# A change to a kernel

A Trainium2 kernel in Tile. Each change is traced through the code before it is run; then its result is given, and at the end why.

## The inputs

From the reference program:

~~~python
kernel_name = 'mk_conv_seq_d2_conv_nhwc64_677f05'
~~~

The reference program's inputs, by name, type and shape:

~~~text
x: float32 [4, 256, 256, 64]
L0_conv_g1: float32 [64]
L0_conv_b1: float32 [64]
L0_conv_g2: float32 [64]
L0_conv_b2: float32 [64]
L0_conv_w_te: float32 [64, 128]
L0_conv_b_te: float32 [128]
L0_conv_w_fc: float32 [256, 256]
L0_conv_b_fc: float32 [256]
L0_conv_w_tp: float32 [128, 64]
L0_conv_b_tp: float32 [64]
L0_conv_w_fe: float32 [64, 128]
L0_conv_b_fe: float32 [128]
L0_conv_w_dw: float32 [3, 3, 1, 128]
L0_conv_b_dw: float32 [128]
L0_conv_w_fp: float32 [128, 64]
L0_conv_b_fp: float32 [64]
L1_conv_w_real: float32 [64, 128, 128]
L1_conv_w_imag: float32 [64, 128, 128]
~~~

## The kernel

This version passes the check below. Parts that the changes do not touch are left out, as marked.

~~~python
from contextlib import ExitStack
from itertools import zip_longest
import numpy as np
import concourse.bass as bass
import concourse.tile as tile
from concourse import mybir
# ... lines 7 to 12 stand in the diff
PSUM = bass.MemoryType.PSUM
DRAM = bass.MemoryType.DRAM
P = 128
N = 256
C = 64
HID = 128
KERNEL = 25
EPS = 1e-3
NPOS = float(N * N)
def _tables():
    n = np.arange(N)
# ... lines 24 to 29 stand in the diff
    ihr = cos[kh, :P] / NPOS
# ... lines 31 to 36 stand in the diff
        for s in range(t - left, t - left + KERNEL):
            avg[t, min(max(s, 0), N - 1)] += 1.0 / KERNEL
    rest = np.eye(N) - avg
# ... lines 40 to 54 stand in the diff
    plain = np.ones((P, 2))
    for par in range(2):
        xre[: P // 2, par] = cos[quarter, par::2]
        xre[P // 2 :, par] = sin[quarter, par::2]
        xre[P // 2, par] = (cos, sin)[par][P // 2, par::2]
        plain[P // 2 + 1 - par :, par] = 0.0
    xim = xre * np.where(plain == 1.0, 1.0, -1.0)[:, :, None]
    xre, xim = xre.reshape(P, -1), xim.reshape(P, -1)
    bc = np.zeros((P, 2, P // 2))
    bs = np.zeros((P, 2, P // 2))
    for par in range(2):
# ... lines 66 to 69 left out
    parts = {
# ... lines 71 to 75 left out
        "bc": bc.reshape(P, -1),
        "bs": bs.reshape(P, -1),
        "ihr": ihr,
        "ihi": ihi,
        "edge": edge,
        "f1": np.concatenate([fr, fi], axis=1),
# ... lines 82 to 88 stand in the diff
        cols[name] = (at, at + m.shape[1])
        at += m.shape[1]
    return np.concatenate(list(parts.values()), axis=1).astype(np.float32), cols
_TABLES, _COLS = _tables()
_L0_END = _COLS["ihi"][1]
_L1_START = _COLS["edge"][1]
@with_exitstack
def conv_seq_kernel(ctx: ExitStack, tc: tile.TileContext, a: dict, tables: bass.AP, out: bass.AP):
    nc = tc.nc
# ... lines 98 to 104 stand in the diff
    def bank(name):
        return psum.tile([P, 512], F32, tag="bank", name=name)
    def column(ap):
        return ap.rearrange("(p o) -> p o", o=1)
    def row(ap):
        return ap.rearrange("(o n) -> o n", o=1)
    def const(shape, name):
        return consts.tile(shape, F32, tag=name, name=name)
    SW, CG = 16, 8
    x2_d = spill1.tile([B, N, C // CG, N // SW, CG, SW], F32, tag="x2_d", name="x2_d")
    tab = const([P, _L0_END], "tab")
    def table(name):
        return tab[:, _COLS[name][0] : _COLS[name][1]]
    halves = lambda name: table(name).rearrange("p (k n) -> p k n", k=2)
    dh, xre, xim = halves("dh"), halves("xre"), halves("xim")
    plain, turned = table("plain"), table("turned")
    bc, bs = halves("bc"), halves("bs")
# ... lines 122 to 129 stand in the diff
    v_dc = const([P, 1], "v_dc")
    w_tp = const([P, C], "w_tp")
    nw_tp = const([P, C], "nw_tp")
# ... lines 133 to 143 stand in the diff
            if j not in state:
# ... lines 145 to 151 stand in the diff
        def square(j):
            n = src(j).shape[1]
            squares[j] = shared.tile([P, n, C], F32, tag="sq", name=f"sq_{name(j)}")
            nc.scalar.activation(squares[j], src(j), AF.Square)
# ... lines 156 to 173 stand in the diff
        n = src.shape[1]
        nc.gpsimd.tensor_tensor(dst, src, rstd.unsqueeze(2).to_broadcast([P, n, C]), ALU.mult)
    def prepare(prep):
        def load(shape, name, src):
            t = prep.tile(shape, F32, tag=name, name=name)
            nc.sync.dma_start(t, src)
            return t
        w_te = load([C, HID], "w_te", a["w_te"])
        g1 = load([C, 1], "g1", column(a["g1"]))
        b1 = load([C, 1], "b1", column(a["b1"]))
        b_te = load([HID, 1], "b_te", column(a["b_te"]))
# ... lines 185 to 190 left out
        w_fe = prep.tile([P, HID], F32, tag="w_fe", name="w_fe")
        g2 = prep.tile([P, 1], F32, tag="g2", name="g2")
        for par in range(2):
            nc.sync.dma_start(w_fe[par * C : (par + 1) * C], a["w_fe"])
            nc.sync.dma_start(g2[par * C : (par + 1) * C], column(a["g2"]))
        b2 = load([C, 1], "b2", column(a["b2"]))
        b_fe = load([HID, 1], "b_fe", column(a["b_fe"]))
        b_dw = load([HID, 1], "b_dw", column(a["b_dw"]))
        taps = a["w_dw"].rearrange("y x i o -> (y x i) o")
        w_dw = load([9, HID], "w_dw", taps)
        w_dwb = load(
# ... lines 202 to 208 stand in the diff
        for lo in (0, C):
            dst = centre[lo : lo + C, lo : lo + C]
            nc.vector.tensor_scalar(dst, dst, -(float(C) ** -0.5), None, ALU.add)
        w_teg = prep.tile([C, HID], F32, tag="w_teg", name="w_teg")
        nc.vector.tensor_scalar(w_teg, w_te, g1, None, ALU.mult)
        ps = bank("ps_teT")
        nc.tensor.matmul(ps[:, :C], w_teg, centre[:C, :C], start=True, stop=True)
        w_tegT = prep.tile([HID, C], F32, tag="w_tegT", name="w_tegT")
        nc.vector.tensor_copy(w_tegT, ps[:, :C])
        yield
        ps = bank("ps_wp")
        for k in range(2):
            nc.tensor.matmul(
                ps[k * C : (k + 1) * C, : 2 * HID], w_tegT, w_fc[:, k, :], start=True, stop=True
            )
        nc.vector.tensor_copy(wp, ps[:, : 2 * HID])
        ps = bank("ps_dc")
        nc.tensor.matmul(ps[:, 0:1], w_te, b1, start=True, stop=True)
        nc.vector.tensor_scalar(v_dc, ps[:, 0:1], b_te, NPOS, ALU.add, ALU.mult)
        nc.vector.tensor_scalar(nw_tp, w_tp, -1.0, None, ALU.mult)
        nc.vector.tensor_scalar(b_tp, b_tp, 2.0 * NPOS, None, ALU.mult)
        nc.vector.memset(at_dc, 1.0)
        yield
        w_feg = prep.tile([P, HID], F32, tag="w_feg", name="w_feg")
        nc.vector.tensor_scalar(w_feg, w_fe, g2, None, ALU.mult)
        ps = bank("ps_feg")
# ... lines 235 to 252 stand in the diff
            (wc_main[0:C, 1], 0, 0),
            (wc_main[C:P, 1], C, 1),
            (wc_half[0:C], 0, 2),
            (wc_half[C:P], C, 0),
        ):
# ... lines 258 to 264 stand in the diff
        yield
        ps = bank("ps_b9")
        nc.tensor.matmul(
            ps[0:9, :HID], b2.to_broadcast([C, 9]), w_fe[0:C], start=True, stop=True
        )
        b9 = prep.tile([9, HID], F32, tag="b9", name="b9")
        nc.vector.tensor_tensor(b9, b_fe9, ps[0:9, :HID], ALU.add)
        r_edge = prep.tile([9, HID], F32, tag="r_edge", name="r_edge")
        nc.vector.scalar_tensor_tensor(r_edge, b9, -1.0, w_dw, ALU.mult, ALU.mult)
        ps = bank("ps_ec")
# ... lines 275 to 282 stand in the diff
        nc.vector.tensor_reduce(sum9, ps[:, 0:9], AX.X, ALU.add)
        ps = bank("ps_bfe")
        nc.tensor.matmul(ps[:, 0:1], w_fe[0:C], b2, start=True, stop=True)
        bp = prep.tile([P, 1], F32, tag="bp", name="bp")
        nc.vector.tensor_scalar(bp, ps[:, 0:1], b_fe, sum9, ALU.add, ALU.mult)
        nc.vector.tensor_tensor(b_conv, bp, b_dw, ALU.add)
    y_ds, u_ds = {}, {}
    def forward_h(pool):
        WH = 2
        NCH = P // 2 // WH
        flat = lambda t: t.rearrange("p t f w c -> p (t f w) c")
        chunks, rstd, sums, pss, yts, out = ({} for _ in range(6))
        def load(j):
            b, q = divmod(j, NCH)
            w0 = q * WH
            xt = pool.tile([P, 2, 4, WH, C], F32, tag="xt", name=f"xt_{j}", bufs=3)
            cols = lambda at, n: x[b, :, at : at + n, :].rearrange("(t p) w c -> p t w c", p=P)
            for f in range(2):
                nc.sync.dma_start(xt[:, :, 2 * f], cols(f * P + w0, WH))
                if q == 0:
                    nc.sync.dma_start(xt[:, :, 2 * f + 1, 0:1], cols(f * P + P - 1, 1))
                    nc.sync.dma_start(xt[:, :, 2 * f + 1, 1:2], cols(f * P + P // 2, 1))
                else:
                    nc.sync.dma_start(xt[:, :, 2 * f + 1], cols(f * P + P - w0 - 1, WH))
            chunks[j] = xt
        stats = statistics(pool, rstd, lambda j: flat(chunks[j]), str)
        def scaled(j):
            xt = flat(chunks[j])
            scale(xt, xt, rstd.pop(j))
# ... lines 312 to 322 left out
        def quarters(j):
            xt, xb = chunks[j], sums[j]
            one, two = xb[:, :, :, 0], xb[:, :, :, 1, ::-1]
            new = [xt[:, :, 0:4:3], xt[:, :, 1:3]]
            if j % NCH == 0:
                nc.vector.tensor_copy(xt[:, :, 0:4:2, 0], one[:, :, :, 0])
                nc.vector.tensor_copy(xt[:, :, 1:4:2, 0], two[:, :, :, 0])
                one, two = one[:, :, :, 1], two[:, :, :, 1]
                new = [v[:, :, :, 1] for v in new]
# ... lines 332 to 349 left out
        def evict(j, m):
# ... lines 351 to 354 left out
            dst = yt[:, :, :, :, m, :]
# ... lines 356 to 367 left out
            for par in range(2):
                rows = y_ds[b][:, par * P : (par + 1) * P].rearrange("k (f r) m c -> k f r m c", f=2)
# ... lines 370 to 374 left out
        def part(f, i):
            return lambda j: f(j, i)
        both = (("fh", halves_h), ("y", transform), ("yt", evict))
# ... lines 378 to 385 left out
    def spectral(pool):
# ... lines 387 to 400 left out
        def begin(j):
            yb = groups[j]
            blocks = [(yb, k) for k in range(KG)]
            if j % NG == 0:
                yr = pool.tile([P, 2, 2, 2 * C], F32, tag="yr", name=f"yr_{j}", bufs=1)
                for r in range(2):
                    for part, mask in enumerate((plain, turned)):
                        at = ((r + part) % 2) * C
# ... lines 409 to 425 left out
        def transform_w(pr):
# ... lines 427 to 429 left out
            ps = bank(f"ps_x_{pr['n']}")
            for j, (blk, k) in enumerate(blocks):
                for t in range(2):
                    for r, tb in enumerate((xre, xim)):
# ... lines 434 to 442 left out
            if pr["last"] and pr["g"] + 1 < B * NG:
                begin(pr["g"] + 1)
        def spectrum(pr):
            xs = pool.tile([P, 2, N], F32, tag="xs", name=f"xs_{pr['n']}")
            pr["xs"] = xs.rearrange("p j n -> p (j n)")[:, : pr["nf"]]
            nc.scalar.copy(pr["xs"], pr.pop("x"))
        def mix(pr, half):
            nf, rhs = pr["nf"], pr["xs"]
            cols = slice(half * HID, (half + 1) * HID)
            pss = [bank(f"ps_p_{pr['n']}_{half}_{r}") for r in range(2)]
            for r, ps in enumerate(pss):
                rows = slice(r * C, (r + 1) * C)
                nc.tensor.matmul(
                    ps[:, :nf],
                    wp[rows, cols],
                    rhs[rows],
                    start=True,
                    stop=r == 1 or not pr["special"],
                )
            if pr["special"]:
                nc.tensor.matmul(pss[0][:, 0:1], w_fc[:, 0, cols], v_dc, start=False, stop=True)
            pr["re", half], pr["im", half] = (ps[:, :nf] for ps in pss)
        def second(pr, half):
            gt = pool.tile([P, 2, 512], F32, tag=f"g{half}", name=f"g_{pr['n']}_{half}")
            pr["gt", half] = gt[:, :, : pr["nf"]]
            nc.scalar.copy(pr["gt", half][:, 1], pr.pop(("im", half)))
        def both(pr, half):
            gt, re = pr["gt", half], pr.pop(("re", half))
            for i, op in enumerate((ALU.add, ALU.subtract)):
                nc.vector.tensor_tensor(gt[:, i], re, gt[:, 1], op)
        def activate(pr, half):
            g = pr["gt", half]
            nc.scalar.activation(g, g, AF.Gelu, bias=b_fc[:, half : half + 1])
        def fold(pr, half):
            g = pr["gt", half]
            op = (ALU.add, ALU.subtract)[half]
            nc.gpsimd.tensor_tensor(g[:, 0], g[:, 0], g[:, 1], op)
        def project(pr):
            dr, di = (pr.pop(("gt", half))[:, 0] for half in range(2))
            ps = bank(f"ps_z_{pr['n']}")
            if pr["special"]:
                nf = N
                first = slice(0, N), slice(N, 2 * N)
                parts = (
# ... lines 487 to 529 left out
        for j in range(0, B * NG, 2):
            at = (max(i for i, pr in enumerate(prs) if pr["g"] == j + 1) + 3) // 2
            steps[at], steps[at + 1], ended[at + 2] = (j, 0), (j, 1), j
        half_sums, parts = {}, {}
        def back_w(n):
# ... lines 535 to 537 left out
            pss = [bank(f"ps_u_{j}_{par}_{i}") for i in range(2)]
# ... lines 539 to 558 left out
        def combine_w(n):
# ... lines 560 to 566 left out
            dst = ut.rearrange("p k q r c -> p r q k c")
# ... lines 568 to 578 left out
        def finish_w(n):
            flat = lambda t: t.rearrange("p k q r c -> p (k q r c)")
            if n in ended:
                j = ended[n]
                even, sums = half_sums.pop(j)
# ... lines 584 to 587 left out
            if n in steps and steps[n][1]:
# ... lines 589 to 594 left out
                even, odd = half_sums[j]
                nc.vector.tensor_tensor(flat(odd), flat(even), flat(odd), ALU.add)
                spill_w(j, 0, odd)
        def part(f, half):
            return lambda i: f(prs[i], half)
        pairs = {
# ... lines 601 to 607 left out
        by_half = {"m": mix, "gc": second, "b": both, "g": activate, "p": fold}
        ops = {k: lambda i, f=f: f(prs[i]) for k, f in pairs.items()}
        ops |= {f"{k}{h}": part(f, h) for k, f in by_half.items() for h in range(2)}
        ops |= {"u": back_w, "us": sines, "uc": combine_w, "uf": finish_w}
        return load_group, begin, ops
# ... lines 613 to 620 stand in the diff
        fixed, firsts = {}, {}
        quarters = ((0, 0, False), (1, 1, True), (1, 0, False), (0, 1, True))
        def load_u(j):
# ... lines 624 to 630 stand in the diff
                nc.sync.dma_start(uc, src[:, lo : lo + W])
            elif down:
                nc.sync.dma_start(uc[:, : W - 1], src[:, P // 2 + 1 - W :])
                nc.sync.dma_start(uc[:, W - 1], fixed[b][:, quarter - 1])
            else:
                nc.sync.dma_start(uc[:, 1:], src[:, 1:W])
                nc.sync.dma_start(uc[:, 0], fixed[b][:, quarter - 1])
            if q == 0:
                firsts[j] = pool.tile([P, 2, C], F32, tag="first", name=f"first_{b}", bufs=1)
                nc.sync.dma_start(firsts[j], u_ds[b][0][:, 1, 0])
        def first_column(j):
            if j[1] == 0:
                col = ucs[j][:, 0]
                nc.vector.tensor_tensor(col, col, firsts.pop(j)[:, ::-1], ALU.add)
        def load_columns(j):
            b, q = j
            if q == 0:
                raw = firsts[b] = pool.tile([P, 4, 2, C], F32, tag="raw", name=f"raw_{b}", bufs=1)
                for i in range(2):
                    nc.sync.dma_start(raw[:, 2 * i : 2 * i + 2], u_ds[b][i][:, :, 0])
        def other_columns(j):
# ... lines 652 to 654 left out
            raw = firsts.pop(b)
# ... lines 656 to 658 left out
            tt = nc.vector.tensor_tensor
            total, diff = t[:, 2], t[:, 3]
            tt(t[:, 0], raw[:, 0], swapped(raw[:, 1]), ALU.subtract)
            tt(t[:, 1], raw[:, 2], swapped(raw[:, 3]), ALU.subtract)
            tt(raw[:, 1], raw[:, 2], swapped(raw[:, 3]), ALU.add)
            tt(total, t[:, 0], t[:, 1], ALU.add)
            tt(diff, t[:, 0], t[:, 1], ALU.subtract)
            tt(raw[:, 0, 0], diff[:, 1], total[:, 0], ALU.subtract)
            tt(raw[:, 0, 1], diff[:, 0], total[:, 1], ALU.add)
            nc.vector.scalar_tensor_tensor(
                raw[:, 2, 0], total[:, 0], -1.0, diff[:, 1], ALU.mult, ALU.subtract
            )
            tt(raw[:, 2, 1], total[:, 1], diff[:, 0], ALU.subtract)
            nc.sync.dma_start(fixed[b], raw[:, 0:3])
# ... lines 673 to 681 stand in the diff
            pss = [bank(f"ps_s_{name(j)}_{i}") for i in range(2)]
            for r, tb in enumerate((ihr, ihi)):
                for i in range(2):
                    nc.tensor.matmul(
                        pss[i],
                        tb[i * C : (i + 1) * C],
                        uc[i * C : (i + 1) * C, ::-1, 1 - r, :]
                        if down
                        else uc[i * C : (i + 1) * C, :, r, :],
# ... lines 691 to 693 left out
            left["s", j] = [ps.rearrange("p (w c) -> p w c", c=C) for ps in pss]
        def residual_even(j):
            x1, se = x1s[j], left["s", j][0]
            nc.vector.tensor_tensor(
                x1, x1, se.unsqueeze(1).to_broadcast([P, 2, W, C]), ALU.add
            )
        def residual_odd(j):
            x1, so = x1s[j], left.pop(("s", j))[1]
            for t, op in enumerate((ALU.add, ALU.subtract)):
                nc.vector.tensor_tensor(x1[:, t], x1[:, t], so, op)
        stats = statistics(pool, rstd, lambda j: rows(x1s[j]), name)
# ... lines 705 to 813 stand in the diff
            for par in range(2):
# ... lines 815 to 828 stand in the diff
            ps = bank(f"ps_ft_{name(j)}_{half}")
            pv = left["f", j, half] = ps.rearrange("p (t w c) -> p t w c", t=2, c=C)
            for t in range(2):
                for i in range(2):
                    nc.tensor.transpose(
                        pv[:, t, 2 * i : 2 * i + 2, :].rearrange("p w c -> p (w c)"),
                        fs[:, i, t],
                        ident,
                    )
        def store(j, half):
            b, q = j
# ... lines 840 to 846 stand in the diff
                    st[:, t, :, w0 : w0 + 4].rearrange("p c w -> p w c"),
                    x1s[j][:, t, 4 * half : 4 * half + 4, :],
                    pv[:, t],
                    ALU.add,
                )
            stores[b, s] = count + 1, st
            if count + 1 == SW // 4:
                for t in range(2):
                    nc.sync.dma_start(
                        x2_d[b, t * P : (t + 1) * P, :, s].rearrange("p g c w -> p g (c w)"),
                        st[:, t].rearrange("p (g c) w -> p g (c w)", c=CG),
                    )
        def part(f, *args):
            return lambda j: f(j, *args)
        def when(f, is_first):
            return lambda j: f(j) if (j[1] == 0) == is_first else None
        ops = {
# ... lines 864 to 869 left out
            "cc": other_columns,
            "s": back_h,
            "r0": residual_even,
            "r1": residual_odd,
            **dict(zip(("cq", "cr", "cR", "cm", "cM", "cp"), stats)),
            "cx": scaled,
            "gm": part(products, FIRST),
            "gh": part(products_beside, FIRST),
# ... lines 878 to 883 stand in the diff
            "tt": channels,
            "T": row_sums,
            "gc_": evict_first,
            "cf": combine_first,
            "ce": combine_rest,
            "a": activate,
            "o": finish,
            "fs": finished,
            "ft": turn,
            "st": store,
        }
        ops |= {f"{k}{i}": part(f, i) for k, f in by_half.items() for i in range(2)}
        return ops
    m_d = spill1.tile([C, P, 2, N], F32, tag="m_d", name="m_d")
    def matrices(pool):
        t1 = pool.tile([P, tables.shape[1] - _L1_START], F32, tag="t1", name="t1", bufs=1)
        nc.sync.dma_start(t1, tables[:, _L1_START:])
        def table1(name):
            return t1[:, _COLS[name][0] - _L1_START : _COLS[name][1] - _L1_START]
        f1, f2, icr, ici = (table1(k) for k in ("f1", "f2", "icr", "ici"))
        avgT = table1("avgT")
        CG = 4
        w = {}
        def load(c):
            for k, name in enumerate(("w_real", "w_imag")):
                w[c, k] = pool.tile([P, CG, P], F32, tag=f"w{k}", name=f"w{k}_{c}", bufs=3)
                nc.sync.dma_start(w[c, k], a[name][c : c + CG].rearrange("c m k -> m c k"))
        pss, vss = {}, {}
        def first(c):
# ... lines 913 to 967 left out
    CM, CO = 2, 2
# ... lines 969 to 982 left out
    def layer1(c, b0, mts, xc, pool):
        nf = BH * N
        oc = None
        for i in range(CG):
            if i % CO == 0:
                oc = pool.tile([P, 2, BH, CO, N], F32, tag="oc", name=f"oc_{c + i}_{b0}", bufs=2)
            for to in range(2):
# ... lines 990 to 998 left out
                dst = oc[:, to, :, i % CO, :]
                src = ps[:, :nf].rearrange("p (b n) -> p b n", n=N)
                bias = b_fp[:, c + i : c + i + 1]
# ... lines 1002 to 1005 left out
            if i % CO == CO - 1:
                at = c + i + 1 - CO
                for to in range(2):
                    for b in range(BH):
                        nc.scalar.dma_start(
                            out[b0 + b, to * P : (to + 1) * P, at : at + CO, :], oc[:, to, b]
# ... lines 1012 to 1018 left out
    chunk_at, at = {}, 0
    for b in range(B):
        at = max(at, S0 + opened(b) + 2)
        for q in range(COLS):
            chunk_at[at] = (b, q)
            at += 1
    END = at + 4
    FOLLOWS = """
        fq fl | fr fl | fR fr | fm fq | fM fm fR | fp fM | fx fp | fa fx y0:-1 y1:-1 | fb fa
        fh0 fb | fh1 fb | y0 fh0 fh1 | y1 fh0 fh1 | yt0 y0 | yt1 y1
        xs x m0:-2 m1:-2 | m0 xs | m1 xs | gc0 m0 z:-2 | gc1 m1 z:-2 | b0 gc0 | b1 gc1 | g0 b0 | g1 b1
# ... lines 1030 to 1037 stand in the diff
    def numbered(text):
        return [(w.split(":")[0], int(w.split(":")[1]) if ":" in w else 0) for w in text.split()]
    follows = {}
    for line in FOLLOWS.replace("\n", "|").split("|"):
        if line.strip():
            (op, _), *names = numbered(line)
            follows[op] = names
# ... lines 1045 to 1051 stand in the diff
    """)
    FIRST = numbered("""
        v mm:-4 mt:-4 mm:-2 y1:-2 fq fl:1 vc fr yt1:-2 y0:-2 fm fR mm fM v:1 fq:1 fa:-1 v:2 fb:-1 fp
        fh1:-1 fm:1 fh0:-1 mt:-2 yt0:-2 fr:1 y1:-1 fR:1 y0:-1 fx mt fM:1 fa fb fp:1 fh0 fl:2 fh1
        fx:1 vc:2 vc:1 yt0:-1 yt1:-1
    """)
    SPECTRUM = numbered("""
        hv hm fr m0:-1 x g1:-1 xs p1:-1 ht gc0:-1 x:1 fq hc m0 z:-2 b0:-1 y1:-2 xs:1 fm gc0 m1 fR
        zs:-2 g0:-1 gc1 w:-2 fx:-1 fl:1 y0:-2 fM zt:-2 b0 p0:-1 fp z:-1 fa:-1 fb:-1 yt1:-2 fh1:-1 u
        b1 yt0:-2 zs:-1 us fh0:-1 uc m1:1 w:-1 g0 gc1:1 b1:1 p0 zt:-1 g1 p1 uf
        UL:1 XL:1
    """)
    PAIRS = set("x xs m0 m1 gc0 gc1 b0 b1 g0 g1 p0 p1 z zs w zt".split())
    BACK = {"u", "us", "uc", "uf"}
    MATRICES = {"v", "vc", "mm", "mt"}
    HALF_MATRICES = {"hv": 0, "hc": 0, "hm": 1, "ht": 1}
    BETWEEN = [
        numbered("fl:1 fq fr fR"), numbered("fm fM fp"), numbered("fa:-1 fb:-1 fh0:-1 fh1:-1"),
# ... lines 1070 to 1101 left out
        for op, at in names:
# ... lines 1103 to 1111 left out
        for i, (op, at) in enumerate(FIRST):
# ... lines 1113 to 1115 left out
    with in_order, ExitStack() as right:
        with (
            tc.tile_pool(name="fwd", bufs=2, side="left") as fwd,
            tc.tile_pool(name="mix", bufs=2, side="left") as mixing,
        ):
# ... lines 1121 to 1124 left out
            with ExitStack() as early:
                pool = early.enter_context(tc.tile_pool(name="matrices", bufs=2, side="right"))
                prep = early.enter_context(tc.tile_pool(name="prep", bufs=1, side="right"))
# ... lines 1128 to 1156 left out
        with tc.tile_pool(name="seq", bufs=1, side="left", reuse_waits="tile") as seq:
# ... lines 1158 to 1162 left out
            with tc.tile_pool(name="seq2", bufs=1, side="right", reuse_waits="tile") as seq2:
# ... lines 1164 to 1182 left out
def kernel(**inputs):
# ... lines 1184 to 1195 left out
    tables = nc.dram_tensor("in_tables_dram", _TABLES.shape, F32, kind="ExternalInput").ap()
# ... lines 1197 to 1202 left out
~~~

## The check

Each version is built for the chip and then run in the instruction-level simulator with its race detector on. The run must end, and the outputs must be finite and agree with the reference within bounds. A version can fail by a data race, a semaphore race, a deadlock, NaN or inf, wrong values, a read of memory that it has not written, or a refusal by the build. The simulator fills memory that was never written with NaN and refuses most reads of bytes that still belong to an earlier tile. Tile gives a tile its slot at its first write; tiles of one tag take their slots in the order in which the code first writes them, while other ready work may be reordered; a deadlock over slots is found when the kernel is built.

## Change 1, to the kernel above

~~~diff
--- before.py
+++ after.py
@@ -7,6 +7,7 @@
 from concourse.masks import make_identity
 from concourse._compat import with_exitstack
 F32 = mybir.dt.float32
+I32 = mybir.dt.int32
 AF = mybir.ActivationFunctionType
 ALU = mybir.AluOpType
 AX = mybir.AxisListType
@@ -24,6 +25,8 @@
     ang = 2.0 * np.pi * (np.outer(n, n) % N) / N
     cos, sin = np.cos(ang), np.sin(ang)
     fold = lambda m: m.reshape(2, P, -1).transpose(1, 0, 2).reshape(P, -1)
+    by_four = np.arange(P).reshape(-1, 4).T.reshape(-1)
+    both_halves = np.concatenate([by_four, P + by_four])
     kh = np.concatenate([np.arange(0, P, 2), np.arange(1, P, 2)])
     dh = np.concatenate([cos[:P, kh], -sin[:P, kh]], axis=1)
     dh[:, P] = cos[:P, P]
@@ -31,6 +34,7 @@
     ihi = -sin[kh, :P] / NPOS
     ihr[0] *= 0.5
     ihi[0] = 0.5 * cos[P, :P] / NPOS
+    ihr, ihi = ihr[:, by_four], ihi[:, by_four]
     left = KERNEL - 1 - (KERNEL - 1) // 2
     avg = np.zeros((N, N))
     for t in range(N):
@@ -40,15 +44,17 @@
     fr, fi = cos[:P] @ rest, -sin[:P] @ rest
     icr, ici = 2.0 * cos[:P] / N, -2.0 * sin[:P] / N
     icr[0] *= 0.5
+    fr, fi = fr[:, both_halves], fi[:, both_halves]
     taps = np.arange(9)
     dy, dx = taps // 3, taps % 3
     off_h = np.zeros((9, N))
     off_h[dy == 0, 0] = 1.0
     off_h[dy == 2, N - 1] = 1.0
-    first = np.maximum(off_h, (dx == 0)[:, None])
-    last = np.maximum(off_h, (dx == 2)[:, None])
-    rows = off_h[:, [0, N - 1] * 4]
-    edge = np.zeros((P, 2 * N + 8))
+    planes = np.arange(N).reshape(-1, 4).T.reshape(-1)
+    first = ((1.0 - off_h) * (dx == 0)[:, None])[:, planes]
+    last = ((1.0 - off_h) * (dx == 2)[:, None])[:, planes]
+    rows = off_h[:, [0, N - 1]]
+    edge = np.zeros((P, 2 * N + 2))
     edge[:9] = np.concatenate([first, last, rows], axis=1)
     quarter = np.arange(P // 2)
     xre = np.zeros((P, 2, P))
@@ -82,7 +88,7 @@
         "f2": np.concatenate([-fi, fr], axis=1),
         "icr": icr,
         "ici": ici,
-        "avgT": fold(avg.T),
+        "avgT": fold(avg.T[both_halves]),
     }
     cols, at = {}, 0
     for name, m in parts.items():
@@ -98,7 +104,7 @@
     x = a["x"]
     B = x.shape[0]
     consts = ctx.enter_context(tc.tile_pool(name="consts", bufs=1))
-    psum = ctx.enter_context(tc.tile_pool(name="psum", bufs=8, space=PSUM))
+    psum = ctx.enter_context(tc.tile_pool(name="psum", bufs=6, space=PSUM))
     shared = ctx.enter_context(tc.tile_pool(name="shared", bufs=1))
     spill = ctx.enter_context(tc.tile_pool(name="spill", bufs=3, space=DRAM))
     spill1 = ctx.enter_context(tc.tile_pool(name="spill1", bufs=1, space=DRAM))
@@ -122,8 +128,6 @@
     ihr, ihi = table("ihr"), table("ihi")
     ident = const([P, P], "ident")
     make_identity(nc, ident)
-    minus_half = const([P, 1], "minus_half")
-    nc.vector.memset(minus_half, -0.5)
     wp = const([P, 2 * HID], "wp")
     b_fc = const([P, 2], "b_fc")
     w_fc = const([P, 2, 2 * HID], "w_fc")
@@ -133,11 +137,11 @@
     b_tp = const([1, C], "b_tp")
     at_dc = const([1, 1], "at_dc")
     w_fp = const([P, C], "w_fp")
-    wc_main = const([P, 2, 4, HID], "wc_main")
-    wc_half = const([P, 4, HID], "wc_half")
+    wc_main = const([P, 2, 6, HID], "wc_main")
+    wc_half = const([P, 6, HID], "wc_half")
     b_conv = const([P, 1], "b_conv")
     edge_cols = const([P, 2, N], "edge_cols")
-    edge_rows = const([P, 4, 2], "edge_rows")
+    edge_rows = const([P, 2], "edge_rows")
     def statistics(pool, index, src, name):
         state = {}
         def get(j):
@@ -145,7 +149,7 @@
                 n = src(j).shape[1]
                 state[j] = [
                     pool.tile([P, n], F32, tag=tag, name=f"{tag}_{name(j)}", bufs=bufs)
-                    for tag, bufs in (("total", 2), ("squares", 2), ("var", 3))
+                    for tag, bufs in (("total", 2), ("squares", 2), ("var", 3), ("seed", 3))
                 ]
             return state[j]
         squares = {}
@@ -156,18 +160,32 @@
         def add(j):
             nc.vector.tensor_reduce(get(j)[0], src(j), AX.X, ALU.add)
         def less_mean(j):
-            total, _, var = get(j)
+            total, _, var, _ = get(j)
             nc.vector.scalar_tensor_tensor(var, total, -1.0 / C, total, ALU.mult, ALU.mult)
         def add_squares(j):
             nc.vector.tensor_reduce(get(j)[1], squares.pop(j), AX.X, ALU.add)
         def variance(j):
-            _, total, var = get(j)
+            _, total, var, seed = get(j)
             nc.vector.scalar_tensor_tensor(var, var, C * EPS, total, ALU.add, ALU.add)
+            nc.vector.tensor_scalar(
+                seed.bitcast(I32), var.bitcast(I32), -0.5, float(0x5F3759DF), ALU.mult, ALU.add
+            )
         def root(j):
-            var = state.pop(j)[2]
+            _, _, var, seed = state.pop(j)
             n = var.shape[1]
             rstd = pool.tile([P, n], F32, tag="rstd", name=f"rstd_{name(j)}")
-            nc.gpsimd.tensor_tensor(rstd, var, minus_half.to_broadcast([P, n]), ALU.pow)
+            t = pool.tile([P, 2, n], F32, tag="newton", name=f"newton_{name(j)}", bufs=1)
+            tt, ts = nc.gpsimd.tensor_tensor, nc.gpsimd.tensor_scalar
+            tt(t[:, 0], seed, seed, ALU.mult)
+            tt(t[:, 0], t[:, 0], var, ALU.mult)
+            ts(t[:, 0], t[:, 0], -0.5, 1.5, ALU.mult, ALU.add)
+            tt(rstd, t[:, 0], seed, ALU.mult)
+            tt(t[:, 0], rstd, rstd, ALU.mult)
+            tt(t[:, 0], t[:, 0], var, ALU.mult)
+            ts(t[:, 1], t[:, 0], 0.375, -1.25, ALU.mult, ALU.add)
+            tt(t[:, 1], t[:, 1], t[:, 0], ALU.mult)
+            ts(t[:, 1], t[:, 1], 1.875, None, ALU.add)
+            tt(rstd, t[:, 1], rstd, ALU.mult)
             index[j] = rstd
         return square, add, less_mean, add_squares, variance, root
     def scale(src, dst, rstd):
@@ -202,7 +220,7 @@
             [P, 9, HID], "w_dwb", row(taps.rearrange("k o -> (k o)")).to_broadcast([P, 9 * HID])
         )
         b_fe9 = load([9, HID], "b_fe9", row(a["b_fe"]).to_broadcast([9, HID]))
-        edge = load([9, 2 * N + 8], "edge", tables[0:9, _L0_END:_L1_START])
+        edge = load([9, 2 * N + 2], "edge", tables[0:9, _L0_END:_L1_START])
         yield
         centre = prep.tile([P, P], F32, tag="centre", name="centre")
         nc.vector.tensor_scalar(centre, ident, float(C) ** 0.5, None, ALU.mult)
@@ -235,18 +253,28 @@
         nc.tensor.matmul(ps[:, :HID], centre, w_feg, start=True, stop=True)
         nc.vector.tensor_copy(w_feg, ps[:, :HID])
         yield
-        w_dwh = prep.tile([P, 3, 4, HID], F32, tag="w_dwh", name="w_dwh")
+        w_dwh = prep.tile([P, 3, 6, HID], F32, tag="w_dwh", name="w_dwh")
         tap = lambda dy: w_dwb.rearrange("p (y x) o -> p y x o", x=3)[:, dy]
-        nc.vector.tensor_copy(w_dwh[:, :, 0], tap(0))
-        nc.vector.tensor_copy(w_dwh[:, :, 3], tap(2))
+        nc.vector.tensor_scalar(w_dwh[:, :, 0], tap(0), 0.25, None, ALU.mult)
+        nc.vector.tensor_scalar(w_dwh[:, :, 5], tap(2), -1.0, None, ALU.mult)
         w_mid = prep.tile([P, 3, HID], F32, tag="w_mid", name="w_mid")
         w_sum = prep.tile([P, 3, HID], F32, tag="w_sum", name="w_sum")
         yield
-        nc.vector.tensor_scalar(w_mid, tap(1), 0.5, None, ALU.mult)
+        nc.vector.tensor_scalar(w_mid, tap(1), 1.0 / 6.0, None, ALU.mult)
         nc.vector.tensor_tensor(w_sum, tap(0), tap(2), ALU.add)
         yield
-        for k, op in ((1, ALU.add), (2, ALU.subtract)):
-            nc.vector.scalar_tensor_tensor(w_dwh[:, :, k], w_sum, 0.5, w_mid, ALU.mult, op)
+        for k, op in ((1, ALU.subtract), (2, ALU.add)):
+            nc.vector.scalar_tensor_tensor(
+                w_dwh[:, :, k], w_sum, -1.0 / 6.0, w_mid, ALU.mult, op
+            )
+        yield
+        nc.vector.tensor_scalar(w_sum, tap(2), 1.0 / 6.0, None, ALU.mult)
+        nc.vector.scalar_tensor_tensor(w_sum, tap(0), 1.0 / 24.0, w_sum, ALU.mult, ALU.add)
+        yield
+        for k, half in ((3, 0.5), (4, -0.5)):
+            nc.vector.scalar_tensor_tensor(
+                w_dwh[:, :, k], w_mid, half, w_sum, ALU.mult, ALU.add
+            )
         for dst, lo, dx in (
             (wc_main[0:C, 0], 0, 1),
             (wc_main[C:P, 0], C, 2),
@@ -258,7 +286,7 @@
             yield
             nc.vector.tensor_tensor(
                 dst,
-                w_feg[lo : lo + C].unsqueeze(1).to_broadcast([C, 4, HID]),
+                w_feg[lo : lo + C].unsqueeze(1).to_broadcast([C, 6, HID]),
                 w_dwh[lo : lo + C, dx],
                 ALU.mult,
             )
@@ -275,8 +303,8 @@
         nc.tensor.matmul(ps, r_edge, edge[:, 0 : 2 * N], start=True, stop=True)
         nc.vector.tensor_copy(edge_cols.rearrange("p e n -> p (e n)"), ps)
         ps = bank("ps_er")
-        nc.tensor.matmul(ps[:, 0:8], r_edge, edge[:, 2 * N :], start=True, stop=True)
-        nc.vector.tensor_copy(edge_rows.rearrange("p j e -> p (j e)"), ps[:, 0:8])
+        nc.tensor.matmul(ps[:, 0:2], r_edge, edge[:, 2 * N :], start=True, stop=True)
+        nc.vector.tensor_copy(edge_rows, ps[:, 0:2])
         ps = bank("ps_w9")
         nc.tensor.transpose(ps[:, 0:9], w_dw, ident[0:9, 0:9])
         sum9 = prep.tile([P, 1], F32, tag="sum9", name="sum9")
@@ -613,8 +641,8 @@
     def convolution(pool):
         W = 8
         NCH = N // W
-        TD, XN = 3, 1
-        NP = W // 2
+        RING, XN = 3, 1
+        NP, Q = W // 2, N // 4
         x1s, ucs, xns, ts, ends, stores, gs, left, rstd = ({} for _ in range(9))
         rows = lambda t: t.rearrange("p t w c -> p (t w) c")
         name = lambda j: f"c_{j[0]}_{j[1]}"
@@ -624,7 +652,7 @@
             b, q = j
             quarter, at = divmod(q, NCH // 4)
             i, k, down = quarters[quarter]
-            uc = ucs[j] = pool.tile([P, W, 2, C], F32, tag="uc", name=f"uc_{name(j)}")
+            uc = ucs[j] = pool.tile([P, W, 2, C], F32, tag="uc", name=f"uc_{name(j)}", bufs=1)
             src = u_ds[b][i][:, k]
             if at or quarter == 0:
                 lo = P // 2 + 1 - (at + 1) * W if down else at * W
@@ -673,9 +701,11 @@
         def load_x(j):
             b, q = j
             x1s[j] = pool.tile([P, 2, W, C], F32, tag="x1", name=f"x1_{name(j)}", bufs=6)
-            nc.sync.dma_start(
-                x1s[j], x[b, :, q * W : (q + 1) * W, :].rearrange("(t p) w c -> p t w c", p=P)
-            )
+            src = x[b, :, q * W : (q + 1) * W, :].rearrange("(t i r) w c -> r i t (w c)", t=2, r=4)
+            for r in range(4):
+                nc.sync.dma_start(
+                    x1s[j][r * 32 : (r + 1) * 32].rearrange("p t w c -> p t (w c)"), src[r]
+                )
         def back_h(j):
             uc = ucs.pop(j)
             down = quarters[j[1] // (NCH // 4)][2]
@@ -705,109 +735,154 @@
         def scaled(j):
             xns[j] = pool.tile([P, 2, W, C], F32, tag="xn", name=f"xn_{name(j)}", bufs=XN)
             scale(rows(x1s[j]), rows(xns[j]), rstd.pop(j))
-        tt = pool.tile([P, NP, N + 2], F32, tag="tt", name="tt", bufs=1)
-        nc.vector.memset(tt[:, :, 0 : N + 2 : N + 1], 0.0)
+        PAD = Q + 4
+        tt = pool.tile([P, 10, NP, PAD], F32, tag="tt", name="tt", bufs=1)
+        ONE, FOUR, TWO = 0, 4, 8
+        nc.vector.memset(tt[:, ONE, :, Q : Q + 1], 0.0)
+        nc.vector.memset(tt[:, FOUR + 3, :, 0:1], 0.0)
+        LAST = RING * NP + 1
+        td = pool.tile([P, 6, LAST + 1, Q], F32, tag="td", name="td", bufs=1)
         def to_channels(jj, half):
             ps = bank(f"ps_t_{name(jj)}_{half}")
+            pv = ps.rearrange("p (i r t q) -> p i t r q", i=2, r=4, t=2)
             for i in range(2):
                 for t in range(2):
                     at = 2 * (2 * half + i)
                     nc.tensor.transpose(
-                        ps[:, i * N + t * P : i * N + (t + 1) * P],
+                        pv[:, i, t],
                         xns[jj][:, t, at : at + 2, :].rearrange("p w c -> p (w c)"),
                         ident,
                     )
             left["t", jj, half] = ps
         def channels(jj, half):
-            nc.scalar.copy(
-                tt[:, 2 * half : 2 * half + 2, 1 : N + 1],
-                left.pop(("t", jj, half)).rearrange("p (j h) -> p j h", j=2),
-            )
-        by_row = lambda lo: tt[:, :, lo : lo + N].rearrange("p j (i r) -> p r j i", r=2)
+            ps = left.pop(("t", jj, half)).rearrange("p (j r q) -> p r j q", j=2, r=4)
+            js = slice(2 * half, 2 * half + 2)
+            nc.scalar.copy(tt[:, ONE : ONE + 4, js, 0:Q], ps)
+            nc.scalar.mul(tt[:, FOUR : FOUR + 4, js, 1 : Q + 1], ps, 4.0)
+            nc.scalar.mul(tt[:, TWO : TWO + 2, js, 0:Q], ps[:, 0:4:2], 2.0)
+        def plane(at, q0, to, to_q0):
+            ap = tt[:, at, :, q0 : q0 + Q]
+            dims = list(ap.ap)
+            jump = (to - at) * NP * PAD + to_q0 - q0
+            return bass.AP(ap.tensor, ap.offset, [dims[0], (jump, 2)] + dims[1:])
+        def turn_of(j):
+            return (j[0] * NCH + j[1]) % RING
+        def slots(j):
+            at = turn_of(j) * NP + 1
+            return slice(at, at + NP)
+        a_nb = plane(FOUR + 1, 1, FOUR, 1)
+        c_e = plane(ONE + 3, 0, TWO + 1, 0)
         def row_sums(j, i):
-            td = pool.tile([P, 2, NP, P], F32, tag=f"td{i}", name=f"td{i}_{name(j)}", bufs=TD)
-            if i:
-                even, odd = by_row(1)[:, 0], by_row(1)[:, 1]
-                nc.gpsimd.tensor_tensor(td[:, 0], odd, even, ALU.add)
-                nc.gpsimd.tensor_tensor(td[:, 1], odd, even, ALU.subtract)
-                ks = (1, 2)
+            tt_ = nc.gpsimd.tensor_tensor
+            new = td[:, :, slots(j)]
+            if i == 0:
+                tt_(a_nb, plane(ONE + 3, 0, ONE + 2, 0), a_nb, ALU.subtract)
+                tt_(c_e, c_e, plane(ONE + 1, 0, TWO, 0), ALU.subtract)
+                a_c, nb_e = plane(FOUR + 1, 1, ONE + 3, 0), plane(FOUR, 1, TWO + 1, 0)
+                for k, op in ((1, ALU.add), (2, ALU.subtract)):
+                    tt_(new[:, k : k + 3 : 2], a_c, nb_e, op)
             else:
-                for r in range(2):
-                    nc.gpsimd.tensor_tensor(
-                        td[:, r], by_row(0)[:, r], by_row(2)[:, r], ALU.subtract
+                p_q = plane(ONE + 1, 0, FOUR + 2, 1)
+                tt_(p_q, plane(FOUR + 3, 0, FOUR + 2, 1), plane(ONE + 1, 0, ONE, 1), ALU.subtract)
+                tt_(new[:, 0:6:5], a_nb, p_q, ALU.add)
+        def around(j):
+            m = turn_of(j)
+            for at, src, dst in ((0, 1, LAST), (RING - 1, LAST - 1, 0)):
+                if m == at:
+                    nc.scalar.copy(td[:, :, dst], td[:, :, src])
+        FIRST, REST = (1, 2, 3, 4), (0, 5)
+        banks = {}
+        def product(j, k, par):
+            ps = banks[j][k in REST][par] if k not in (3, 4) else banks[j][2][:, par]
+            half = int(k in (2, 4, 5))
+            return ps[:, half * 256 : (half + 1) * 256]
+        def beside(j, par):
+            q = j[1]
+            skip = int(q == 0 and par == 0)
+            n = NP - skip - int(q == NCH - 1 and par == 1)
+            lo = turn_of(j) * NP + 2 * par + skip
+            return slice(skip, skip + n), slice(lo, lo + n)
+        def products(j, ks):
+            singles = [bank(f"ps_h_{name(j)}_{ks[0]}_{par}") for par in range(2)]
+            if ks is FIRST:
+                pair = psum.tile([P, 2, 512], F32, tag="pair", name=f"ps_hh_{name(j)}", bufs=1)
+                banks[j] = [singles, None, pair]
+            else:
+                banks[j][1] = singles
+            for k in ks:
+                for par in range(2):
+                    nc.tensor.matmul(
+                        product(j, k, par),
+                        wc_main[:, par, k, :],
+                        td[:, k, slots(j)].rearrange("p j q -> p (j q)"),
+                        start=k in (0, 1, 3),
+                        stop=False,
                     )
-                ks = (0, 3)
-            for r, k in enumerate(ks):
-                ts[(*j, k)] = td[:, r]
-        def beside(j, par):
-            b, q = j
-            got = ((0, q - 1, NP - 1, 1), (1, q, 0, NP - 1)) if par == 0 else (
-                (0, q, 1, NP - 1), (NP - 1, q + 1, 0, 1)
-            )
-            return [(s, (b, k), at, n) for s, k, at, n in got if 0 <= k < NCH]
-        def products(j, ks):
-            pss = {
-                (k, par): bank(f"ps_h_{name(j)}_{k}_{par}") for k in ks for par in range(2)
-            }
-            for (k, par), ps in pss.items():
-                nc.tensor.matmul(
-                    ps,
-                    wc_main[:, par, k, :],
-                    ts[(*j, k)].rearrange("p j i -> p (j i)"),
-                    start=True,
-                    stop=False,
-                )
-            left["h", j, ks] = pss
         def products_beside(j, ks):
-            pss = left["h", j, ks]
-            parts = [[(par, *g) for g in beside(j, par)] for par in range(2)]
-            last = [g[-1] for g in parts]
-            by_turns = [g for two in zip_longest(*parts) for g in two if g is not None]
             for k in ks:
-                for g in by_turns:
-                    par, s, at_q, at, n = g
+                for par in range(2):
+                    dst, src = beside(j, par)
                     lo = C * (1 - par)
                     nc.tensor.matmul(
-                        pss[k, par][:, s * P : (s + n) * P],
+                        product(j, k, par)[:, dst.start * Q : dst.stop * Q],
                         wc_half[lo : lo + C, k, :],
-                        ts[(*at_q, k)][lo : lo + C, at : at + n, :].rearrange("p j i -> p (j i)"),
+                        td[lo : lo + C, k, src].rearrange("p j q -> p (j q)"),
                         start=False,
-                        stop=g == last[par],
+                        stop=k in (2, 4, 5),
                     )
-        def product(j, k, par):
-            return left["h", j, FIRST if k in FIRST else REST][k, par].rearrange(
-                "p (j i) -> p j i", j=NP
-            )
-        FIRST, REST = (1, 2), (0, 3)
-        def evict_first(j, par):
-            g = pool.tile([P, NP, N], F32, tag=f"h{par}", name=f"h_{name(j)}_{par}")
-            gs.setdefault(j, {})[par] = g
-            nc.scalar.copy(g[:, :, 1:N:2], product(j, 1, par))
-        def combine_first(j, par):
-            even, odd = (gs[j][par][:, :, r:N:2] for r in range(2))
-            m2 = product(j, 2, par)
-            nc.vector.tensor_tensor(even, odd, m2, ALU.add)
-            nc.vector.tensor_tensor(odd, odd, m2, ALU.subtract)
-        def combine_rest(j, r):
-            for par in range(2):
-                g = gs[j][par][:, :, r:N:2]
-                m = product(j, REST[r], par)
-                nc.vector.tensor_tensor(g, g, m, (ALU.add, ALU.subtract)[r])
+        def evict_first(j, i):
+            if i == 0:
+                s = left["s2", j] = pool.tile(
+                    [P, 2, 2, 256], F32, tag="s", name=f"s_{name(j)}", bufs=1
+                )
+                for par in range(2):
+                    nc.scalar.copy(s[:, 1, par], product(j, 1, par))
+            else:
+                g = gs[j] = pool.tile([P, 4, 2, NP, Q], F32, tag="h", name=f"h_{name(j)}")
+                nc.scalar.copy(
+                    g[:, 3].rearrange("p e j q -> p e (j q)"), banks[j][2][:, :, 0:256]
+                )
+        def planes_of(j):
+            return gs[j].rearrange("p r e j q -> p r e (j q)")
+        def combine_first(j, i):
+            tt_, stt = nc.vector.tensor_tensor, nc.vector.scalar_tensor_tensor
+            s = left["s2", j]
+            if i == 0:
+                for par in range(2):
+                    two = product(j, 2, par)
+                    tt_(s[:, 0, par], s[:, 1, par], two, ALU.add)
+                    tt_(s[:, 1, par], s[:, 1, par], two, ALU.subtract)
+            else:
+                g = planes_of(j)
+                three, four = banks[j][2][:, :, 0:256], banks[j][2][:, :, 256:512]
+                tt_(three, g[:, 3], four, ALU.add)
+                tt_(four, g[:, 3], four, ALU.subtract)
+                tt_(g[:, 0], s[:, 0], three, ALU.add)
+                for r, scale_by, ps in ((3, 8.0, four), (2, 4.0, three), (1, 2.0, four)):
+                    stt(g[:, r], ps, scale_by, s[:, r % 2], ALU.mult, ALU.add)
+                del left["s2", j]
+        def combine_rest(j, par):
+            ps = banks[j][1][par]
+            first = ps[:, 0 : 256 : Q]
+            dims = list(first.ap)
+            ends = bass.AP(first.tensor, first.offset, [dims[0], (256 + Q - 1, 2), dims[1]])
+            rows_add = edge_rows.unsqueeze(2).to_broadcast([P, 2, NP])
+            nc.vector.tensor_tensor(ends, ends, rows_add, ALU.add)
+            g = planes_of(j)[:, 0:4:3, par]
+            nc.vector.tensor_tensor(g, g, ps.rearrange("p (r q) -> p r q", r=2), ALU.add)
+            if par:
+                del banks[j]
         def edges(j):
-            for par in range(2):
-                g = gs[j][par]
-                lo, hi = 0, NP
-                if j[1] == 0 and par == 0:
-                    nc.vector.tensor_tensor(g[:, 0], g[:, 0], edge_cols[:, 0], ALU.add)
-                    lo = 1
-                if j[1] == NCH - 1 and par == 1:
-                    hi = NP - 1
-                    nc.vector.tensor_tensor(g[:, hi], g[:, hi], edge_cols[:, 1], ALU.add)
-                both = g[:, lo:hi, 0 : N : N - 1]
-                nc.vector.tensor_tensor(both, both, edge_rows[:, lo:hi], ALU.add)
-        def activate(j, par):
-            flat = gs[j][par].rearrange("p j h -> p (j h)")
-            nc.scalar.activation(flat, flat, AF.Gelu, bias=b_conv)
+            for par, q, at in ((0, 0, 0), (1, NCH - 1, NP - 1)):
+                if j[1] == q:
+                    col = gs[j][:, :, par, at]
+                    nc.vector.tensor_tensor(
+                        col, col, edge_cols[:, par].rearrange("p (r q) -> p r q", q=Q), ALU.add
+                    )
+        def activate(j, i):
+            g = gs[j].rearrange("p r e j q -> p r (e j q)")
+            rows = g[:, 1:3] if i == 0 else g[:, 0:4:3]
+            nc.scalar.activation(rows, rows, AF.Gelu, bias=b_conv)
         def finish(j, half):
             i0 = 2 * half
             ps = bank(f"ps_f_{name(j)}_{i0}")
@@ -815,14 +890,17 @@
                 nc.tensor.matmul(
                     ps[par * C : (par + 1) * C],
                     w_fp,
-                    gs[j][par][:, i0 : i0 + 2, :].rearrange("p j h -> p (j h)"),
+                    gs[j][:, :, par, i0 : i0 + 2, :].rearrange("p r j q -> p r (j q)"),
                     start=True,
                     stop=True,
                 )
             left["o", j, half] = ps
         def finished(j, half):
             fs = pool.tile([P, 2, 2, P], F32, tag=f"fs{half}", name=f"fs_{name(j)}_{half}", bufs=1)
-            nc.scalar.copy(fs.rearrange("p i t h -> p (i t h)"), left.pop(("o", j, half)))
+            nc.scalar.copy(
+                fs.rearrange("p i t (r q) -> p (i t) r q", r=4),
+                left.pop(("o", j, half)).rearrange("p (r x q) -> p x r q", r=4, x=4),
+            )
             ends[j, half] = fs
         def turn(j, half):
             fs = ends.pop((j, half))
@@ -840,7 +918,7 @@
             pv = left.pop(("f", j, half))
             s, w0 = divmod(q * W + 4 * half, SW)
             if (b, s) not in stores:
-                stores[b, s] = 0, pool.tile([P, 2, C, SW], F32, tag="st", name=f"st_{b}_{s}")
+                stores[b, s] = 0, pool.tile([P, 2, C, SW], F32, tag="st", name=f"st_{b}_{s}", bufs=1)
             count, st = stores[b, s]
             for t in range(2):
                 nc.vector.tensor_tensor(
@@ -878,6 +956,7 @@
             "em": part(products, REST),
             "eh": part(products_beside, REST),
             "cE": edges,
+            "Ta": around,
         }
         by_half = {
             "t": to_channels,
@@ -1030,8 +1109,8 @@
         p0 g0 | p1 g1 | z p0 p1 | zs z w:-1 | w zs | zt w | us u uc:-1 | uc us uf:-1 | uf uc
         cc cl | s ul UL c0 | r0 s xl XL | r1 r0 | cq r1 | cr r1 | cR cr | cm cq | cM cm cR | cp cM
         cx cp t0:-1 t1:-1 | t0 cx | t1 cx | tt0 t0 T0:-1 T1:-1 | tt1 t1 T0:-1 T1:-1
-        T0 tt0 tt1 eh:-2 | T1 tt0 tt1 gh:-2 | gm T1 | gh gm T1:1 | em T0 | eh em T0:1
-        gc_0 gh o1:-2 | gc_1 gh o1:-2 | cf0 gc_0 | cf1 gc_1 | ce0 eh cf0 cf1 | ce1 ce0 | cE ce1
+        T0 tt0 tt1 gh:-2 | T1 T0 eh:-2 | Ta T1 | gm T0 | gh gm Ta:1 | em T1 | eh em Ta:1
+        gc_0 gh | gc_1 gh | cf0 gc_0 | cf1 cf0 gc_1 o1:-2 | ce0 eh cf1 | ce1 ce0 | cE ce1
         a0 cE | a1 cE | o0 a0 a1 | o1 a0 a1 | fs0 o0 ft0:-1 | fs1 o1 ft1:-1 | ft0 fs0 | ft1 fs1
         st0 ft0 | st1 ft1 | vc v | mm vc | mt mm | hc hv | hm hc | ht hm
     """
@@ -1045,7 +1124,7 @@
     FULL = numbered("""
         c0 s cf0:-3 cf1:-3 b0:-1 b1:-1 r0 r1 fx:-1 g0:-1 z:-2 zs:-2 x xs g1:-1 p0:-1 p1:-1
         o0:-4 fs0:-4 o1:-4 fs1:-4 ul:1 cq cr cR cm cM cc:-1 cp t0:-1 tt0:-1 t1:-1 tt1:-1 w:-2 zt:-2
-        cx em:-3 eh:-3 T1:-1 T0:-1 fq fr fR fm fM fp m0 gc0 m1 gc1 ce0:-3 ce1:-3 cE:-3
+        cx em:-3 eh:-3 T0:-1 T1:-1 Ta:-1 fq fr fR fm fM fp m0 gc0 m1 gc1 ce0:-3 ce1:-3 cE:-3
         u us b0 b1 uc z:-1 zs:-1 x:1 xs:1 y0:-2 y1:-2 yt0:-2 yt1:-2 fl:1 a0:-3 a1:-3
         fa:-1 fb:-1 fh0:-1 fh1:-1 ft0:-4 ft1:-4 st0:-4 st1:-4 xl:1 cl w:-1 zt:-1 uf
         g0 g1 p0 p1 gm:-2 gh:-2 gc_0:-2 gc_1:-2 m0:1 gc0:1 m1:1 gc1:1 UL:1 XL:1
~~~

### Trace

1. The hunks, in order.
 - `I32` is added.
 - Tables: `ihr/ihi`, `fr/fi`, `avgT` and the edge planes are permuted. `edge` shrinks to 2N+2.
 - PSUM "bank" drops from 8 to 6 slots.
 - `minus_half` is removed. `wc_main`/`wc_half` hold 6 taps, and `edge_rows` is [P,2].
 - `statistics` gains a `seed` tile and Newton steps on GpSimd.
 - `prepare` builds six tap weights.
 - `uc` and `st` get `bufs=1`. `load_x` becomes four DMAs.
 - `tt` becomes ten planes, and `td` one ring of 14 slots. Products use half banks plus a two-bank "pair" tile.
 - Combine, edge, activation and finish code is reindexed. `Ta` is added to `FOLLOWS` and `FULL`.

2. Row order. `load_x` reads row t*128+4i+r into partition r*32+i. `by_four` at index r*32+i is 4i+r, so the `ihr` columns agree. The residual adds to t=0 and t=1, which is h and h+128, unaffected by a permutation within a half. `x2_d` is then stored permuted. Its consumers contract over rows: the columns of `fr/fi` and the rows of `avg.T` are the input index, and both use `both_halves`. `icr` carries output rows and stays natural. Consistent.

3. Inverse root. `seed` is the integer image of var times -0.5 plus 0x5F3759DF, converted to int32. VectorE computes in fp32, so the value near 1e9 loses about 64 to 128 units, roughly 1e-5 relative. The seed is within about 3.5%. The 1.5-0.5u step gives about 0.2%, and 1.875-1.25u+0.375u² then gives about 1e-8. `less_mean`, `variance` and `root` all unpack four entries. The GpSimd chain stays within the same partitions, so each core reads only its own writes, and Tile tracks the tiles. Is `newton` with one slot a hazard? The next `root` comes after the last read on the same queue, so the slot can come free, and Tile adds the wait for its reuse.

4. Weights. k0 = g0/4. k1 = -(g0+g2)/6 - g1/6. k2 = -(g0+g2)/6 + g1/6. k3, k4 = g0/24 + g2/6 ± g1/12, using `w_mid` = g1/6 and halves. k5 = -g2. `w_sum` is overwritten only after k1 and k2 read it. These are F(4,3) weights with the sign of k5 flipped.

5. Input planes. With d0 = plane 3 at q-1, d1..d4 = planes 0..3, d5 = plane 0 at q+1:
 - `a_nb` becomes (d4-4d2, d3-4d1).
 - `c_e` becomes (d4-d2, 2d3-2d1).
 - k=1 and k=3 take sums, in slots 1 and 3. k=2 and k=4 take differences, in slots 2 and 4.
 - `p_q` is (4d0-d2, 4d3-d5). Adding `a_nb` gives slot 0 = 4d0-5d2+d4 and slot 5 = -(4d1-5d3+d5), matching -g2.
 
 Does i=0 destroy something i=1 needs? It writes planes 5, 4, 3 and 9. i=1 reads 7, 6, 1, 0 and the intended results in 5 and 4. `T1 T0` orders them.

6. Borders. `FOUR+3` index 0 and `ONE` index 64 are zeroed once. `channels` writes 1..64 and 0..63 there, so both zeros survive. Every other element read is written per chunk, `TWO` planes from `ps[:, 0:4:2]` included.

7. Ring. Turn 0 owns slots 1-4, turn 1 owns 5-8, turn 2 owns 9-12. For par 0 the slice starts one slot early; for par 1 it starts at own+1.
 - First chunk: skip=1, slots 1-3, so slot 0 is unread.
 - Chunk 2 (turn 2): par 1 reads 11-14 if the offset is 2·4+2+... Corrected in the next step.

8. lo = 2·4+2 = 10, so slots 10-13. Slot 13 is the copy of slot 1, made by `around` of chunk 3, and `gh ... Ta:1` orders it. Chunk 3, par 0, reads slots 0-3, with slot 0 copied from 12 at chunk 2. The last chunk of a batch drops one column on par 1.
 
 Overwriting: T0(j) reuses the slots of j-3, last read by gh(j-2). `T0 ... gh:-2` and `T1 ... eh:-2` cover that, and `Ta` follows T1. In `FULL`, T1:-1 comes after eh:-3. The tile dependency tracking also sees these.

9. PSUM accumulation. For a single bank, k=1 has start and N=256, then k=2 has start False. The Trainium skill's PSUM page says first_mm clears the whole 2 KiB bank over the written quadrants, so k=2 finds clear bits and overwrites, then `beside` adds. k=3/k=4 share a pair bank in the same way, and k=0/k=5 a single bank. No second start falls inside an open bank, since each bank gets one start, from k=1, k=3 or k=0, and `products_beside` has start False. Stop falls on the second half of the bank, and last_mm has no effect on the data.

10. Output. s0 = m1+m2, s1 = m1-m2. `three` = m3+m4, `four` = m3-m4, with m3 copied to `g[:, 3]` first. Rows: s0+three, s1+2four, s0+4three, s1+8four; `combine_rest` adds m0 to row 0 and m5 to row 3. Each VectorE operation has one PSUM input and writes fp32, as the Trainium skill's PSUM page requires. `ends` touches elements 0,64,128,192 and 319,..: q=0 of row 0 and q=63 of row 3. Edge columns exclude the corner rows, which `rows` now adds, equal to the old maximum.

11. Layout after. `finish` streams (r,j,q) as 512 columns. `finished` splits them r, x=(i,t), q=32 and writes (r q), which is the partition order of `x1s`. `activate` covers rows 1,2 and 0,3. A 3-D moving operand against a 2-D output was already used in `back_h`.

12. Slots. PSUM is 6 + 2 = 8 banks. Around the `FULL` boundary: two h banks and two `re` banks live, then `s` takes two, six in all. `cf0:-3` then frees two without needing a later matmul. `em` 2 plus m0/m1 peaks at five. `pair` is freed by `cf1:-3` before `gm:-2`. Some transform bodies are left out, so the other phases cannot be counted exactly; their evictions run on other engines.
 `uc` at one slot: `s` precedes `ul:1`. `st`: the next tile waits for its store DMAs, which depend on earlier adds only. `h` has no explicit count, and gc_1(i-2) precedes o1(i-3), so it needs two. The pool's default is not printed where `convolution` is called. The older `o1:-2` edge has the same distance, for the two `h` tags this replaces.

13. Space. The ring is 21504 B against 24576 before; `tt` grows by 6752; `s` adds 4096; `uc` and `st` give back up to 12288; `wc_main` and `wc_half` add 3072; `prep` adds 3072. The total cannot be formed.

14. Weighing. No certain fault was found. The riskiest new access is the wrapped slot 13 read, closed by `gh gm Ta:1`. Residual risks are the hand-built `bass.AP` operands, PSUM slots at six and unprinted schedule lines. The forecast is that the version passes.

Verdict before the run: it passes the check (chance of passing: 75 in 100).

### Result

The version passed the check.

## Why change 1 passed

A near version failed with a data race:

~~~text
PsumBankConflict: PSUM bank conflict (core 0): PE WRITE(ps_h_c_0_0_2_8736) and the earlier PE WRITE(ps_h_c_0_0_2_8736) both use PSUM bank 6, partitions 0-31, and nothing orders them: the earlier instruction is PE instruction #2258 and engine PE is only synchronized with PE instructions through #2242. PSUM collision: two Tensor Engine matmuls from different row tiles (stationary operands at SBUF partitions 64 and 0, tiling mode 64x128) write the same PSUM bank quadrant (partitions 0-127 and 0-127) without ordering. The PE array runs different row tiles of one tiling mode concurrently; on trn2 this is NRT error 1004 (PSUM_COLLISION) at 4 or more fp32 columns per matmul and silently wrong sums  [cut]
~~~

From that version to this one (the hunks that bear on the fault; 10 others are left out):

~~~diff
--- before.py
+++ after.py
@@ -794,6 +791,10 @@
                 if m == at:
                     nc.scalar.copy(td[:, :, dst], td[:, :, src])
-        FIRST, REST = (1, 3, 2, 4), (0, 5)
+        FIRST, REST = (1, 2, 3, 4), (0, 5)
         banks = {}
+        def product(j, k, par):
+            ps = banks[j][k in REST][par] if k not in (3, 4) else banks[j][2][:, par]
+            half = int(k in (2, 4, 5))
+            return ps[:, half * 256 : (half + 1) * 256]
         def beside(j, par):
             q = j[1]
@@ -803,79 +804,73 @@
             return slice(skip, skip + n), slice(lo, lo + n)
         def products(j, ks):
+            singles = [bank(f"ps_h_{name(j)}_{ks[0]}_{par}") for par in range(2)]
             if ks is FIRST:
-                banks[j] = {k: bank(f"ps_h_{name(j)}_{k}") for k in ks}
+                pair = psum.tile([P, 2, 512], F32, tag="pair", name=f"ps_hh_{name(j)}", bufs=1)
+                banks[j] = [singles, None, pair]
             else:
-                banks[j][0], banks[j][5] = banks[j][3], banks[j][4]
+                banks[j][1] = singles
             for k in ks:
-                ps = banks[j][k].rearrange("p (e j q) -> p e (j q)", e=2, q=Q)
                 for par in range(2):
                     nc.tensor.matmul(
-                        ps[:, par],
+                        product(j, k, par),
                         wc_main[:, par, k, :],
                         td[:, k, slots(j)].rearrange("p j q -> p (j q)"),
-                        start=ks is FIRST and par == 0,
+                        start=k in (0, 1, 3),
                         stop=False,
                     )
-        def product_beside(j, k, par):
-            ps = banks[j][k].rearrange("p (e j q) -> p e j q", e=2, q=Q)
-            lo = C * (1 - par)
-            dst, src = beside(j, par)
-            nc.tensor.matmul(
-                ps[:, par, dst].rearrange("p j q -> p (j q)"),
-                wc_half[lo : lo + C, k, :],
-                td[lo : lo + C, k, src].rearrange("p j q -> p (j q)"),
-                start=False,
-                stop=True,
-            )
-        def products_beside(j, pairs):
-            for odd, even in pairs:
-                product_beside(j, odd, 1)
-                product_beside(j, even, 0)
-        seen = {}
-        def products_beside_rest(j, i):
-            if i and row_work["n"] == seen.pop(j):
-                pss = [bank(f"ps_gap_{name(j)}_{k}") for k in range(2)]
-                for k, ps in enumerate(pss):
-                    half = ident[k * C : (k + 1) * C]
-                    nc.tensor.matmul(ps[:, 0:C], half, half[:, 0:C], start=True, stop=True)
-            products_beside(j, [((0, 5), (5, 0))[i]])
-            if not i:
-                seen[j] = row_work["n"]
+        def products_beside(j, ks):
+            for k in ks:
+                for par in range(2):
+                    dst, src = beside(j, par)
+                    lo = C * (1 - par)
+                    nc.tensor.matmul(
+                        product(j, k, par)[:, dst.start * Q : dst.stop * Q],
+                        wc_half[lo : lo + C, k, :],
+                        td[lo : lo + C, k, src].rearrange("p j q -> p (j q)"),
+                        start=False,
+                        stop=k in (2, 4, 5),
+                    )
         def evict_first(j, i):
             if i == 0:
-                left["s2", j] = pool.tile([P, 2, 512], F32, tag="s", name=f"s_{name(j)}", bufs=1)
-                nc.scalar.copy(left["s2", j][:, 1], banks[j].pop(1))
+                s = left["s2", j] = pool.tile(
+                    [P, 2, 2, 256], F32, tag="s", name=f"s_{name(j)}", bufs=1
+                )
+                for par in range(2):
+                    nc.scalar.copy(s[:, 1, par], product(j, 1, par))
             else:
-                gs[j] = pool.tile([P, 4, 2, NP, Q], F32, tag="h", name=f"h_{name(j)}")
-                nc.scalar.copy(planes_of(j)[:, 3], banks[j][3])
+                g = gs[j] = pool.tile([P, 4, 2, NP, Q], F32, tag="h", name=f"h_{name(j)}")
+                nc.scalar.copy(
+                    g[:, 3].rearrange("p e j q -> p e (j q)"), banks[j][2][:, :, 0:256]
+                )
         def planes_of(j):
-            return gs[j].rearrange("p r e j q -> p r (e j q)")
+            return gs[j].rearrange("p r e j q -> p r e (j q)")
         def combine_first(j, i):
-            tt_ = nc.vector.tensor_tensor
+            tt_, stt = nc.vector.tensor_tensor, nc.vector.scalar_tensor_tensor
             s = left["s2", j]
             if i == 0:
-                two = banks[j].pop(2)
-                tt_(s[:, 0], s[:, 1], two, ALU.add)
-                tt_(s[:, 1], s[:, 1], two, ALU.subtract)
+                for par in range(2):
+                    two = product(j, 2, par)
+                    tt_(s[:, 0, par], s[:, 1, par], two, ALU.add)
+                    tt_(s[:, 1, par], s[:, 1, par], two, ALU.subtract)
             else:
-                g, three, four = planes_of(j), banks[j][3], banks[j][4]
+                g = planes_of(j)
+                three, four = banks[j][2][:, :, 0:256], banks[j][2][:, :, 256:512]
                 tt_(three, g[:, 3], four, ALU.add)
                 tt_(four, g[:, 3], four, ALU.subtract)
-                for r, scale_by, ps in ((2, 4.0, three), (1, 2.0, four)):
-                    nc.vector.scalar_tensor_tensor(
-                        g[:, r], ps, scale_by, s[:, r % 2], ALU.mult, ALU.add
-                    )
-        def combine_rest(j, i):
-            ps = banks[j][(0, 5)[i]]
-            ends = ps.rearrange("p (e q) -> p e q", q=Q)[:, :, (0, Q - 1)[i]]
-            nc.vector.tensor_tensor(
-                ends, ends, edge_rows[:, i : i + 1].to_broadcast([P, 2 * NP]), ALU.add
-            )
-            s, g = left["s2", j], planes_of(j)
-            if i == 0:
-                nc.vector.tensor_tensor(g[:, 0], s[:, 0], ps, ALU.add)
-            else:
-                nc.vector.scalar_tensor_tensor(g[:, 3], ps, 8.0, s[:, 1], ALU.mult, ALU.add)
-                del left["s2", j], banks[j]
+                tt_(g[:, 0], s[:, 0], three, ALU.add)
+                for r, scale_by, ps in ((3, 8.0, four), (2, 4.0, three), (1, 2.0, four)):
+                    stt(g[:, r], ps, scale_by, s[:, r % 2], ALU.mult, ALU.add)
+                del left["s2", j]
+        def combine_rest(j, par):
+            ps = banks[j][1][par]
+            first = ps[:, 0 : 256 : Q]
+            dims = list(first.ap)
+            ends = bass.AP(first.tensor, first.offset, [dims[0], (256 + Q - 1, 2), dims[1]])
+            rows_add = edge_rows.unsqueeze(2).to_broadcast([P, 2, NP])
+            nc.vector.tensor_tensor(ends, ends, rows_add, ALU.add)
+            g = planes_of(j)[:, 0:4:3, par]
+            nc.vector.tensor_tensor(g, g, ps.rearrange("p (r q) -> p r q", r=2), ALU.add)
+            if par:
+                del banks[j]
         def edges(j):
             for par, q, at in ((0, 0, 0), (1, NCH - 1, NP - 1)):
@@ -958,6 +953,7 @@
             "cx": scaled,
             "gm": part(products, FIRST),
-            "gh": part(products_beside, ((1, 2), (3, 4), (2, 1), (4, 3))),
+            "gh": part(products_beside, FIRST),
             "em": part(products, REST),
+            "eh": part(products_beside, REST),
             "cE": edges,
             "Ta": around,
~~~

The easiest place to break was `products_beside`. Its half-height matmuls read stationary rows `lo = C * (1 - par)`: 64 for par 0, 0 for par 1. These are different row tiles of one tiling mode. The Trainium skill's PSUM page says different row tiles must not write one bank at the same time and that software must order them.

`product` keeps them apart by giving each par its own bank. `singles` is built per `par`, and `banks[j][2][:, par]` picks one 512-column bank of `pair`. A bank therefore holds two taps (1 and 2, 3 and 4, or 0 and 5), both from the same row tile. The full-height main matmuls use all 128 rows.

The near version made one bank for each of taps 1 to 4 (taps 0 and 5 reused those of 3 and 4), with `ps[:, par]` splitting it between both pars. Its `gh` list `((1, 2), (3, 4), (2, 1), (4, 3))` issues tap 2 par 0 (rows 64) second and tap 2 par 1 (rows 0) fifth. Two matmuls into other banks stand between them, and nothing orders them. The message names `ps_h_c_0_0_2`, operands at 64 and 0, so this is likely the pair. Spacing by queue position was not accepted as order.

The trace in hindsight. The forecast was right, but no step tested the deciding risk. Step 9 checks `first_mm` clearing and accumulation in the shared half banks, soundly. It never asks which stationary rows write each bank.

One false statement: step 7's "par 1 reads 11-14". With turn 2, `lo` is 2·4+2 = 10 and n is 4, so the slots are 10-13, as step 8 says.

Step 12 rested on left-out lines for slot counts outside `FULL` and for the pool default behind tag `h`. Step 13 could not form the total. The pass settles those doubts for the build: the slots and the space suffice, and the hand-built `bass.AP` operands are accepted. A run on a chip was not run.

To carry over. When a change packs several half-height matmul outputs into one PSUM bank, list the stationary start partition of every writer of that bank; different row tiles of one tiling mode that write the same bank quadrant need separate banks or real ordering, and interleaving other matmuls between them is not that ordering.
